# A change to a kernel

A Trainium2 kernel in raw Bass. Each change is traced through the code before it is run; then its result is given, and at the end why.

## The inputs

From the reference program:

~~~python
kernel_name = 'mk_early_fusion_embed_d2_tok_img768_r4_28ceae'
~~~

The reference program's inputs, by name, type and shape:

~~~text
x: float32 [32, 3, 96, 96]
x_txt: int32 [32, 128]
mask_BS_i2_0: int32 [32, 128]
L0_tok_W_repr: float32 [5, 3]
L0_tok_b_repr: float32 [5]
L0_tok_W_proj: float32 [5, 192, 256]
L0_tok_b_proj: float32 [5, 192]
L0_txt_token_table: float32 [8000, 192]
L0_txt_segm_table: float32 [3, 192]
L0_attn_Wqkv: float32 [576, 192]
L0_attn_Wproj: float32 [192, 192]
L0_attn_Wv: float32 [16, 256]
L0_attn_bv: float32 [16]
L0_ffn_gate_weight: float32 [8, 192]
L0_ffn_w1: float32 [8, 192, 768]
L0_ffn_b1: float32 [8, 768]
L0_ffn_w2: float32 [8, 768, 192]
L0_ffn_b2: float32 [8, 192]
L1_attn_Wq: float32 [192, 192]
L1_attn_bq: float32 [192]
L1_attn_Wk: float32 [192, 192]
L1_attn_bk: float32 [192]
L1_attn_Wv: float32 [192, 192]
L1_attn_bv: float32 [192]
L1_attn_Wo: float32 [192, 192]
L1_attn_bo: float32 [192]
L1_attn_rel_emb: float32 [65, 16]
L1_ffn_gate_w: float32 [8, 192]
L1_ffn_gate_b: float32 [8]
L1_ffn_W1: float32 [8, 192, 192]
L1_ffn_B1: float32 [8, 192]
L1_ffn_W3: float32 [8, 192, 192]
L1_ffn_B3: float32 [8, 192]
L1_ffn_W2: float32 [8, 96, 192]
L1_ffn_B2: float32 [8, 192]
L1_ffn_Ws1: float32 [192, 192]
L1_ffn_Bs1: float32 [192]
L1_ffn_Ws3: float32 [192, 192]
L1_ffn_Bs3: float32 [192]
L1_ffn_Ws2: float32 [96, 192]
L1_ffn_Bs2: float32 [192]
~~~

## The kernel

This version passes the check below. Parts that the changes do not touch are left out, as marked.

~~~python
from contextlib import ExitStack
import numpy as np
import concourse.bass as bass
from concourse import mybir
# ... lines 5 to 10 stand in the diff
B = 32
NI = 36
NT = 128
T = NI + NT
S = B * T
D = 192
G = 2
GF = D // G
NH = 12
HG = NH // G
HS = D // NH
EPS = 1e-5
SCALE = 0.25
TR = 84
T0 = (0, 80)
# ... lines 26 to 31 left out
def staged(eng, main, parts):
# ... lines 33 to 44 left out
    with eng.Fori(1, B // 2 - 1) as pair:
# ... lines 46 to 59 left out
def rows_of(h, b, j, n):
    return h[bass.ds(b * T + T0[j], n), :]
@stage
def build_attention0(nc, h_in, h_out, c):
    with ExitStack() as ctx:
        def sb(name, shape):
            return ctx.enter_context(nc.sbuf_tensor("a0_" + name, shape, F32))
        def ps(name, shape):
            return ctx.enter_context(nc.psum_tensor("a0_" + name, shape, F32))
        def sem(name):
            return nc.alloc_semaphore(name="a0_" + name)
# ... lines 71 to 83 left out
        half = sb("half", [TR, 2])
# ... lines 85 to 130 left out
        p_c = p_q[0:GF, 0, 0:G * T].rearrange("p (g t) -> p g t", g=G)
# ... lines 132 to 180 left out
        def _(sp):
            sp.wait_ge(cleared, 1)
            for dst, src in consts:
                sp.dma_start(dst, src).then_inc(const_in, 16)
# ... lines 185 to 201 left out
        def _(pool):
# ... lines 203 to 206 left out
            nc.gpsimd.memset(half[:], -0.5).then_inc(cleared, 1)
# ... lines 208 to 212 left out
            def root(b, p):
# ... lines 214 to 217 left out
                nc.gpsimd.tensor_tensor(rstd[:], var_eps[:], half[:], ALU.pow).then_inc(rstd_ready, 1)
                pool.wait_ge(rstd_ready, b + 1)
                nc.gpsimd.tensor_tensor(shift[:], minus[:], rstd[:], ALU.mult).then_inc(shift_ready, 1)
            def sums(b, tail, sets, summed, diag):
                nc.gpsimd.tensor_tensor(sets[:, :, 0:10], tail[:, :, 15:160:16], one[:], ALU.mult).then_inc(summed, 1)
                pool.wait_ge(summed, 4 * b + 1)
                nc.gpsimd.tensor_tensor(sets[:, :, 10:15], sets[:, :, 0:10:2], sets[:, :, 1:10:2], ALU.add
                                        ).then_inc(summed, 1)
                pool.wait_ge(summed, 4 * b + 2)
                nc.gpsimd.tensor_tensor(sets[:, :, 15:17], sets[:, :, 10:14:2], sets[:, :, 11:14:2], ALU.add
                                        ).then_inc(summed, 1)
                pool.wait_ge(summed, 4 * b + 3)
                nc.gpsimd.tensor_tensor(sets[:, :, 17:18], sets[:, :, 15:16], sets[:, :, 16:17], ALU.add
                                        ).then_inc(summed, 1)
                pool.wait_ge(summed, 4 * b + 4)
# ... lines 233 to 249 left out
        def _(dve):
            dve.wait_ge(const_in, 16 * len(consts))
            dve.wait_ge(cleared, 8)
            def statistics(b, p):
# ... lines 254 to 257 left out
                nc.vector.tensor_copy(carrier[:], half[:, 0:1])
                for j in range(2):
                    nc.vector.bn_aggr(mean_var[:, j, :], stats[:, j, :]).then_inc(aggr, 1)
            def scan(src, tail, scanned):
                for g in range(G):
                    nc.vector.tensor_tensor_scan(tail[:, g, :], reset[:], src[:, g, :], 0.0, ALU.mult, ALU.add
# ... lines 264 to 285 left out
            def shift_logits(b, p):
                dve.wait_ge(lg_scaled, 2 * b + 2)
                nc.vector.tensor_reduce(lmax[:], lg[:], AX, ALU.max).then_inc(lmax_ready, 1)
# ... lines 289 to 291 left out
            def sum_weights(b, p):
                dve.wait_ge(exp_done, b + 1)
                nc.vector.reduce_sum(lsum[:], ex[:], AX).then_inc(lsum_ready, 1)
# ... lines 295 to 301 left out
            def context(b, p):
# ... lines 303 to 306 left out
                nc.vector.tensor_tensor(ct[:], tail_part[:], p_c, ALU.add).then_inc(ct_ready, 1)
# ... lines 308 to 370 left out
        def _(pe):
# ... lines 372 to 394 left out
            def heads_out(b, p, r):
                g, odd = ROUNDS[r]
                wait_reuse(pe, outer_ready, NRD * b + r)
                for a in range(3):
                    for m in range(NM):
                        rows = slice(32 * m, 32 * m + 32)
                        src = qkv[p][rows, 2 + g, :] if a < 2 else qkv[p][rows, 4 + g, :]
# ... lines 402 to 493 left out
def build_attention1(nc, h_in, h_out, c, slots):
    with ExitStack() as ctx:
        def sb(name, shape):
            return ctx.enter_context(nc.sbuf_tensor("a1_" + name, shape, F32))
        def ps(name, shape):
            return ctx.enter_context(nc.psum_tensor("a1_" + name, shape, F32))
        def sem(name):
            return nc.alloc_semaphore(name="a1_" + name)
# ... lines 502 to 517 left out
        half = sb("half", [TR, 2])
# ... lines 519 to 546 left out
        p_c = ps("p_c", [128, 512])
# ... lines 548 to 593 left out
        def _(sp):
            for dst, src in consts:
                sp.dma_start(dst, src).then_inc(const_in, 16)
# ... lines 597 to 610 left out
            def clear(b, p):
                sp.dma_start(slots[bass.ds(b * PAD, PAD), :], c["pad"][bass.ds(b * PAD, PAD), :]).then_inc(slots_cleared, 16)
# ... lines 613 to 616 left out
        def _(pool):
            nc.gpsimd.memset(half[:], -0.5).then_inc(cleared, 1)
# ... lines 619 to 626 left out
            def root(b, p):
# ... lines 628 to 630 left out
                nc.gpsimd.tensor_tensor(rstd[:], var_eps[:], half[:], ALU.pow).then_inc(rstd_ready, 1)
# ... lines 632 to 653 left out
        def _(dve):
# ... lines 655 to 661 left out
            nc.vector.memset(p_c[:, NQUAD * TP:512], 1.0).then_inc(prepared, 1)
# ... lines 663 to 704 left out
            def main(b, p, place):
                for k in range(NGR):
# ... lines 707 to 709 left out
                    nc.vector.tensor_reduce(ntop[0:rows, QG * k:QG * k + n],
                                            p_s[0:rows, k % 2, 0:n * T].rearrange("p (i t) -> p i t", i=n),
                                            AX, ALU.max, negate=True).then_inc(ntop_ready, 1)
                    place((k, 1))
            def turn_sums(b, p):
                dve.wait_ge(context_done, b + 1)
                nc.vector.transpose(sums_t[:].rearrange("p a b -> p (a b)"), p_c[:]).then_inc(sums_turned, 1)
# ... lines 717 to 783 left out
        def _(pe):
# ... lines 785 to 864 left out
            def context(b, p):
# ... lines 866 to 869 left out
                for quad in range(NQUAD):
                    for j in range(2):
                        for i in range(HQ):
                            h = HQ * quad + i
                            mm = nc.tensor.matmul(
                                p_c[32 * i:32 * i + 32, quad * TP:(quad + 1) * TP], v_one[p][0:TOWN[j], j, h, :],
# ... lines 876 to 894 left out
NTILE = S // 128
CH = 4
NCH = NTILE // CH
E0 = 8
H0 = 768
M0 = H0 // 128
KEPT = 2 * S
# ... lines 902 to 904 left out
NCHK = -(-(KEPT + 8 * (PC - 1) - PC + 1) // PC)
# ... lines 906 to 909 left out
def in_pairs(eng, step):
    for p in range(2):
        step(p, p)
    with eng.Fori(1, NTILE // 2) as pair:
        for p in range(2):
            step(pair * 2 + p, p)
    step(NTILE - 1, 0)
@stage
def build_norm(nc, pre, h_in, ident_in, gate_in, t, order, more):
    with ExitStack() as ctx:
        def sb(name, shape):
            return ctx.enter_context(nc.sbuf_tensor(pre + name, shape, F32))
        def sem(name):
            return nc.alloc_semaphore(name=pre + name)
# ... lines 924 to 929 left out
        pairs = [range(i, min(i + 2, NTILE)) for i in range(0, NTILE, 2)]
# ... lines 931 to 936 left out
        half = sb("half", [128, NTILE])
# ... lines 938 to 940 left out
        loaded = sem("loaded")
        more_in = sem("more_in")
        h_loaded = [sem(f"h_loaded{k}") for k in range(len(groups))]
        half_ready = sem("half_ready")
# ... lines 945 to 955 left out
        def _(sp):
            for k, tiles in enumerate(groups):
                part = slice(tiles[0], tiles[-1] + 1)
                sp.dma_start(h[:, part, :], h_in.rearrange(order, p=128)[:, part, :]).then_inc(h_loaded[k], 16)
                if k == 0:
                    sp.dma_start(ident[:], ident_in).then_inc(loaded, 16)
                    sp.dma_start(wg[:], gate_in).then_inc(loaded, 16)
            for dst, src in more:
                sp.dma_start(dst, src).then_inc(more_in, 16)
# ... lines 965 to 967 left out
        def _(pool):
            nc.gpsimd.memset(half[:], -0.5).then_inc(half_ready, 1)
            pool.wait_ge(half_ready, 1)
            for k, tiles in enumerate(groups):
                part = slice(tiles[0], tiles[-1] + 1)
                pool.wait_ge(var_ready, k + 1)
                nc.gpsimd.tensor_tensor(rstd[:, part], var[:, part], half[:, part], ALU.pow).then_inc(rstd_ready, 1)
        @block.vector
        def _(dve):
# ... lines 977 to 1002 left out
            for k, tiles in enumerate(groups):
# ... lines 1004 to 1008 left out
            for b, tiles in enumerate(banks):
# ... lines 1010 to 1013 left out
        def _(act):
            for n, pair in enumerate(pairs):
# ... lines 1016 to 1020 left out
        def _(pe):
            pe.wait_ge(loaded, 32)
            def turn(n):
                pe.wait_ge(xn_ready, pairs[n][-1] + 1)
                wait_reuse(pe, xt_copied, n - 1)
                w = 128 * len(pairs[n])
                for k, i in enumerate(pairs[n]):
# ... lines 1028 to 1041 left out
            for n, pair in enumerate(pairs):
# ... lines 1043 to 1046 left out
def expert_softmax(nc, dve, vec, at, exp_done, logits, shifted, stat, n):
    wide = [128, NTILE, n]
    nc.vector.tensor_reduce(stat[:], logits[:], AX, ALU.max).then_inc(vec, 1)
    dve.wait_ge(vec, at + 1)
    nc.vector.tensor_tensor(shifted[:], logits[:], stat[:].unsqueeze(2).broadcast_to(wide), ALU.subtract
                            ).then_inc(vec, 1)
    dve.wait_ge(exp_done, 1)
    nc.vector.reduce_sum(stat[:], shifted[:], AX).then_inc(vec, 1)
    dve.wait_ge(vec, at + 3)
    nc.vector.reciprocal(stat[:], stat[:]).then_inc(vec, 1)
    dve.wait_ge(vec, at + 4)
    nc.vector.tensor_tensor(logits[:], shifted[:], stat[:].unsqueeze(2).broadcast_to(wide), ALU.mult
                            ).then_inc(vec, 1)
    dve.wait_ge(vec, at + 5)
    return at + 5
@stage
def build_gate0(nc, c, t):
    with ExitStack() as ctx:
        def sb(name, shape, dt=F32):
# ... lines 1066 to 1089 stand in the diff
        p_r = ctx.enter_context(nc.psum_tensor("g0_p_r", [128, 512], F32))
        p_t = ctx.enter_context(nc.psum_tensor("g0_p_t", [128, 512], F32))
        loaded = sem("loaded")
        cleared = sem("cleared")
        vec = sem("vec")
        shift_done = sem("shift_done")
        exp_done = sem("exp_done")
# ... lines 1097 to 1112 stand in the diff
            act.wait_ge(vec, 2)
# ... lines 1114 to 1146 stand in the diff
                                         ALU.mult, ALU.add).then_inc(vec, 1)
            dve.wait_ge(vec, at + 5)
            nc.vector.tensor_tensor(before[:], before[:], tie_rank[:], ALU.subtract).then_inc(vec, 1)
            dve.wait_ge(vec, at + 6)
            nc.vector.tensor_tensor(tie_rank[:], p_r[:, 0:E0 * NTILE], before[:], ALU.add).then_inc(vec, 1)
            dve.wait_ge(vec, at + 7)
            nc.vector.scalar_tensor_tensor(before[:], tie_rank[:], room[:], ties[:].rearrange("p e t -> p (e t)"),
                                           ALU.is_lt, ALU.mult).then_inc(vec, 1)
            dve.wait_ge(vec, at + 8)
            nc.vector.tensor_tensor(above[:], above[:], before[:].rearrange("p (e t) -> p e t", e=E0), ALU.add
                                    ).then_inc(vec, 1)
            dve.wait_ge(vec, at + 9)
            nc.vector.tensor_tensor(gate[:], score[:].rearrange("p e t -> p t e"),
# ... lines 1160 to 1171 stand in the diff
@stage
def build_gate1(nc, c, t):
    with ExitStack() as ctx:
        def sb(name, shape, dt=F32):
            return ctx.enter_context(nc.sbuf_tensor("g1_" + name, shape, dt))
        def sem(name):
            return nc.alloc_semaphore(name="g1_" + name)
        E, GR, ET, FAR_OFF = E1 - 1, (E1 - 1) // 2, (E1 - 1) * NTILE, 65536.0
        logits, sel, slot, rows, late = t["logits"], t["sel"], t["slot"], t["rows"], t["late"]
        prob = logits[:].rearrange("p t e -> p e t")
        shifted = sb("shifted", [128, NTILE, E])
        stat = sb("stat", [128, NTILE])
        bias = sb("bias", [128, E])
        biased = sb("biased", [128, NTILE, E])
        group = sb("group", [128, NTILE, GR])
# ... lines 1187 to 1195 left out
        lower = sb("lower", [128, 128])
# ... lines 1197 to 1199 left out
        ones = sb("ones", [128, 128])
        tot = sb("tot", [128, ET])
        before = sb("before", [128, E, NTILE])
# ... lines 1203 to 1208 left out
        low = sb("low", [128, E, NTILE])
        high = sb("high", [128, E, NTILE])
# ... lines 1211 to 1216 left out
        loaded = sem("loaded")
# ... lines 1218 to 1220 left out
        counted = sem("counted")
        vec = sem("vec")
# ... lines 1223 to 1225 left out
        def _(sp):
            sp.dma_start(bias[:], c["gate_b"].broadcast_to([128, E])).then_inc(loaded, 16)
            sp.dma_start(earlier[:], c["earlier"]).then_inc(loaded, 16)
            sp.dma_start(number[:], c["number"].broadcast_to([128, E])).then_inc(loaded, 16)
            for dst, src in ((lower[:], c["lower"]), (iota[:], c["iota"]), (starts[:], c["starts"]),
                             (dest[:], c["dest"])):
                sp.dma_start(dst, src).then_inc(table_in, 16)
        @block.gpsimd
        def _(pool):
            nc.gpsimd.memset(ones[:], 1.0).then_inc(ones_ready, 1)
        @block.tensor
        def _(pe):
# ... lines 1238 to 1241 left out
            nc.tensor.matmul(p_t[:, 0:ET], ones[:], flat, start=True, stop=True)
            nc.tensor.matmul(p_r[:, 0:ET], lower[:], flat, start=True, stop=True).then_inc(counted, 1)
# ... lines 1244 to 1248 left out
        def _(dve):
# ... lines 1250 to 1257 left out
            def ranks(x, n, out):
                a = better[:].rearrange("p t i j -> p t (i j)")[:, :, 0:n * n].rearrange("p t (i j) -> p t i j", i=n)
                q = equal[:].rearrange("p t i j -> p t (i j)")[:, :, 0:n * n].rearrange("p t (i j) -> p t i j", i=n)
                for i in range(n):
                    mine = x[:, :, i:i + 1].broadcast_to([128, NTILE, n])
                    nc.vector.tensor_tensor(a[:, :, i, :], x, mine, ALU.is_gt).then_inc(vec, 1)
                    nc.vector.tensor_tensor(q[:, :, i, :], x, mine, ALU.is_equal).then_inc(vec, 1)
# ... lines 1265 to 1273 left out
                link(nc.vector.reduce_sum(out, a, AX))
            dve.wait_ge(loaded, 48)
# ... lines 1276 to 1280 left out
            link(nc.vector.tensor_scalar(out_of_group[:], out_of_group[:], 2.0, -1e30, ALU.is_ge, ALU.mult))
            for i in range(2):
                link(nc.vector.tensor_tensor(biased[:, :, i:E:2], biased[:, :, i:E:2], out_of_group[:], ALU.add))
            for k in range(2):
                link(nc.vector.tensor_reduce(top[:], biased[:], AX, ALU.max))
                link(nc.vector.tensor_tensor(at_top[:], biased[:], top[:].unsqueeze(2).broadcast_to([128, NTILE, E]),
                                             ALU.is_equal))
                link(nc.vector.tensor_tensor(at_top[:], at_top[:], number[:].unsqueeze(1)
                                             .broadcast_to([128, NTILE, E]), ALU.mult))
                link(nc.vector.tensor_reduce(lowest[:], at_top[:], AX, ALU.min))
                link(nc.vector.tensor_tensor(hot[k][:], at_top[:], lowest[:].unsqueeze(2)
                                             .broadcast_to([128, NTILE, E]), ALU.is_equal))
# ... lines 1293 to 1299 left out
            dve.wait_ge(counted, 1)
            side(nc.vector.reduce_sum(cnt[:], p_t[:, 0:ET].rearrange("p (e t) -> p e t", e=E), AX))
            link(nc.vector.tensor_copy(tot[:], p_t[:, 0:ET]))
            flat = before[:].rearrange("p e t -> p (e t)")
            side(nc.vector.tensor_tensor(above[:], cnt[:].unsqueeze(2).broadcast_to([128, E, NTILE]),
                                         starts[:].unsqueeze(1).broadcast_to([128, E, NTILE]), ALU.is_gt))
            link(nc.vector.tensor_tensor_scan(flat, ones[:, 0:1].broadcast_to([128, ET]), tot[:], 0.0,
                                              ALU.mult, ALU.add))
            side(nc.vector.reduce_sum(n_ch[:], above[:], AX))
            link(nc.vector.tensor_tensor(flat, flat, tot[:], ALU.subtract))
            side(nc.vector.tensor_tensor_scan(end_ch[:], ones[:, 0:E], n_ch[:], 0.0, ALU.mult, ALU.add))
            link(nc.vector.tensor_tensor(pos[:], p_r[:, 0:ET].rearrange("p (e t) -> p e t", e=E), before[:], ALU.add))
            link(nc.vector.tensor_tensor(base[:], end_ch[:], n_ch[:], ALU.subtract))
            side(nc.vector.tensor_tensor(over[:], iota[:, 0:NCH1].unsqueeze(2).broadcast_to([128, NCH1, E - 1]),
                                         end_ch[:, 0:E - 1].unsqueeze(1).broadcast_to([128, NCH1, E - 1]), ALU.is_ge))
            link(nc.vector.scalar_tensor_tensor(base[:], base[:], 128.0, before[:, :, 0], ALU.mult, ALU.subtract))
            link(nc.vector.tensor_tensor(pos[:], pos[:], base[:].unsqueeze(2).broadcast_to([128, E, NTILE]), ALU.add))
            side(nc.vector.scalar_tensor_tensor(low[:], pos[:], -FAR_OFF, sel[:], ALU.add, ALU.mult))
            link(nc.vector.tensor_tensor(high[:], pos[:], sel[:], ALU.mult))
            side(nc.vector.tensor_reduce(first[:], low[:].rearrange("p e t -> p t e"), AX, ALU.min))
            link(nc.vector.tensor_reduce(last[:], high[:].rearrange("p e t -> p t e"), AX, ALU.max))
            side(nc.vector.tensor_scalar(slot[:, 0, :], first[:], FAR_OFF, None, ALU.add))
            side(nc.vector.tensor_copy(slot[:, 1, :], last[:]))
            side(nc.vector.tensor_tensor(low[:], low[:], first[:].unsqueeze(1).broadcast_to([128, E, NTILE]),
                                         ALU.is_equal))
            link(nc.vector.tensor_tensor(high[:], high[:], last[:].unsqueeze(1).broadcast_to([128, E, NTILE]),
                                         ALU.is_equal))
            side(nc.vector.tensor_tensor(low[:], low[:], prob, ALU.mult))
            link(nc.vector.tensor_tensor(high[:], high[:], prob, ALU.mult))
            side(nc.vector.reduce_sum(rows[:, :, D], low[:].rearrange("p e t -> p t e"), AX))
            side(nc.vector.reduce_sum(late[:, :, 0], high[:].rearrange("p e t -> p t e"), AX))
            side(nc.vector.tensor_copy(rows[:, :, D + 1], dest[:, 0, :]))
            side(nc.vector.tensor_copy(late[:, :, 1], dest[:, 1, :]))
            link(nc.vector.reduce_sum(chunk_f[:], over[:], AX))
            link(nc.vector.tensor_copy(t["expert"][:], chunk_f[:]))
@stage
def build_dispatch(nc, pre, w2_rows, picks, c, t, h_out, rows):
    with ExitStack() as ctx:
        def sb(name, shape, dt=F32):
            return ctx.enter_context(nc.sbuf_tensor(pre + name, shape, dt))
        def sem(name):
            return nc.alloc_semaphore(name=pre + name)
        E, ET = 8, 8 * NTILE
        gate, table, chosen = t["gate"], t["table"], t["chosen"]
        lower = sb("lower", [128, 128])
        iota = sb("iota", [128, 128])
        part = sb("part", [128, 2])
        dummy = sb("dummy", [128, SLOTS])
        starts = sb("starts", [128, MAX_CH])
        ones = sb("ones", [128, 128])
# ... lines 1350 to 1352 left out
        before = sb("before", [128, E, NTILE])
# ... lines 1354 to 1364 left out
        this = sb("this", [128, E, NTILE])
# ... lines 1366 to 1377 left out
        loaded = sem("loaded")
        cleared = sem("cleared")
        stored = sem("stored")
        vec = sem("vec")
        sel_ready = sem("sel_ready")
        counted = sem("counted")
# ... lines 1384 to 1387 left out
        consts = [(lower[:], c["lower"]), (iota[:], c["iota"]), (part[:], c["part"]), (dummy[:], c["dummy"]),
# ... lines 1389 to 1391 left out
        def _(sp):
            for dst, src in consts:
                sp.dma_start(dst, src).then_inc(loaded, 16)
# ... lines 1395 to 1403 left out
        def _(pool):
            nc.gpsimd.memset(ones[:], 1.0).then_inc(cleared, 1)
            nc.gpsimd.memset(zeros[:], 0.0).then_inc(cleared, 1)
        @block.vector
        def _(dve):
# ... lines 1409 to 1413 left out
            nc.vector.tensor_scalar(sel[:], gate[:, :, 0:E].rearrange("p t e -> p e t"), 0.0, None, ALU.is_gt
                                    ).then_inc(sel_ready, 1)
            dve.wait_ge(loaded, 16 * len(consts))
            dve.wait_ge(cleared, 2)
            dve.wait_ge(counted, 1)
            link(nc.vector.tensor_copy(tot[:], p_t[:, 0:ET]))
            flat = before[:].rearrange("p e t -> p (e t)")
            link(nc.vector.tensor_tensor_scan(flat, ones[:, 0:1].broadcast_to([128, ET]), tot[:], 0.0,
                                              ALU.mult, ALU.add))
            link(nc.vector.tensor_tensor(flat, flat, tot[:], ALU.subtract))
            link(nc.vector.reduce_sum(cnt[:], tot[:].rearrange("p (e t) -> p e t", e=E), AX))
            link(nc.vector.tensor_tensor(above[:], cnt[:].unsqueeze(2).broadcast_to([128, E, MAX_CH]),
                                         starts[:].unsqueeze(1).broadcast_to([128, E, MAX_CH]), ALU.is_gt))
            link(nc.vector.reduce_sum(n_ch[:], above[:], AX))
            link(nc.vector.tensor_tensor_scan(end_ch[:], ones[:, 0:E], n_ch[:], 0.0, ALU.mult, ALU.add))
            link(nc.vector.tensor_tensor(base[:], end_ch[:], n_ch[:], ALU.subtract))
            link(nc.vector.scalar_tensor_tensor(base[:], base[:], float(PC), before[:, :, 0], ALU.mult, ALU.subtract))
# ... lines 1431 to 1440 left out
            else:
# ... lines 1442 to 1445 left out
                for k in range(picks):
                    link(nc.vector.scalar_tensor_tensor(this[:], earlier[:], float(k), sel[:], ALU.is_equal, ALU.mult))
                    link(nc.vector.tensor_tensor(term[:], this[:], lo_all[:], ALU.mult))
                    link(nc.vector.reduce_sum(lo[:, :, k], term[:].rearrange("p e t -> p t e"), AX))
# ... lines 1450 to 1459 left out
            def step(i, p):
                wait_reuse(dve, listed, i - 1)
                for hot, x, n, ready in ((hi_hot, hi, SLOTS, hi_ready), (lo_hot, lo, 128, lo_ready)):
                    nc.vector.tensor_tensor(
                        hot[p][:], iota[:, 0:n].unsqueeze(1).broadcast_to([128, picks, n]),
                        x[:, bass.ds(i, 1), :].rearrange("p a e -> p (a e)").unsqueeze(2).broadcast_to([128, picks, n]),
                        ALU.is_equal).then_inc(ready, 1)
# ... lines 1467 to 1476 left out
        def _(act):
            act.wait_ge(loaded, 16 * len(consts))
            def step(i, p):
# ... lines 1480 to 1487 left out
        def _(pe):
            pe.wait_ge(loaded, 16 * len(consts))
# ... lines 1490 to 1493 left out
            nc.tensor.matmul(p_t[:, 0:ET], ones[:], flat, start=True, stop=True).then_inc(counted, 1)
            def step(i, p):
# ... lines 1496 to 1516 left out
def build_sparse0(nc, c, t, rows, h_out):
    with ExitStack() as ctx:
        def sb(name, shape, dt=F32):
            return ctx.enter_context(nc.sbuf_tensor("s0_" + name, shape, dt))
        def sem(name):
            return nc.alloc_semaphore(name="s0_" + name)
# ... lines 1523 to 1561 left out
        def _(pool):
# ... lines 1563 to 1581 left out
            def step(i, s):
# ... lines 1583 to 1598 left out
        def _(dve):
# ... lines 1600 to 1606 left out
            def step(i, s):
# ... lines 1608 to 1614 left out
                nc.vector.reduce_sum(gate_s[s][:], picked[:], AX).then_inc(gate_ready, 1)
# ... lines 1616 to 1637 left out
        def _(act):
            def step(i, s):
# ... lines 1640 to 1648 left out
        def _(pe):
# ... lines 1650 to 1678 left out
            def step(i, s):
# ... lines 1680 to 1692 left out
def build_shared(nc, c, t, slots):
    with ExitStack() as ctx:
        def sb(name, shape):
            return ctx.enter_context(nc.sbuf_tensor("sh_" + name, shape, F32))
        def sem(name):
            return nc.alloc_semaphore(name="sh_" + name)
# ... lines 1699 to 1731 left out
        def _(sp):
            for dst, src in ((w13[:], c["shared_w13"]), (w2[:], c["shared_w2"]), (b13[:], c["shared_b13"])):
                sp.dma_start(dst, src).then_inc(w_in, 16)
# ... lines 1735 to 1748 left out
        def _(act):
            act.wait_ge(w_in, 48)
            def step(i, n):
# ... lines 1752 to 1763 left out
        def _(dve):
            dve.wait_ge(w_in, 48)
            def step(i, n):
# ... lines 1767 to 1821 left out
def build_sparse1(nc, c, t, slots, picked, h_out):
    with ExitStack() as ctx:
        def sb(name, shape, dt=F32):
            return ctx.enter_context(nc.sbuf_tensor("s1_" + name, shape, dt))
        def sem(name):
            return nc.alloc_semaphore(name="s1_" + name)
# ... lines 1828 to 1852 left out
        kept = sem("kept")
# ... lines 1854 to 1874 left out
        summed = [sem(f"summed{i}") for i in range(len(parts))]
# ... lines 1876 to 1878 left out
        def _(sp):
            for ch in range(NPAIR):
                if ch >= NX:
                    sp.wait_ge(turned, ch - NX + 1)
                    sp.wait_ge(kept, 2 * (ch - NX) + 2)
# ... lines 1884 to 1892 left out
            for i, part in enumerate(parts):
                sp.wait_ge(summed[i], 1)
# ... lines 1895 to 1898 left out
        def _(pool):
# ... lines 1900 to 1904 left out
            for ch in range(NPAIR):
                pool.wait_ge(y_ready, ch + 1)
                pool.wait_ge(kept, 2 * ch + 2)
# ... lines 1908 to 1911 left out
            for n, i in enumerate(by_pool):
# ... lines 1913 to 1917 left out
                nc.gpsimd.tensor_tensor(h[:, part, :], h[:, part, :], back[1][:, part, :], ALU.add
                                        ).then_inc(summed[i], 1)
        @block.vector
        def _(dve):
            def keep(ch):
                dve.wait_ge(x_in[ch % NX], 16 * (ch // NX) + 16)
                nc.vector.tensor_copy(gate[:, ch, :], x[ch % NX][:, :, D]).then_inc(kept, 1)
                nc.vector.tensor_copy(dest[:, ch, :], x[ch % NX][:, :, D + 1]).then_inc(kept, 1)
# ... lines 1926 to 1945 left out
            for n, i in enumerate(by_dve):
# ... lines 1947 to 1951 left out
                nc.vector.tensor_tensor(h[:, part, :], h[:, part, :], back[1][:, part, :], ALU.add
                                        ).then_inc(summed[i], 1)
        @block.scalar
        def _(act):
# ... lines 1956 to 1959 left out
            def scale(ch):
                act.wait_ge(second_done, ch + 1)
                act.wait_ge(kept, 2 * ch + 2)
# ... lines 1963 to 1989 left out
        def _(pe):
# ... lines 1991 to 2018 left out
            def second(ch):
                pe.wait_ge(hid_copied, ch + 1)
                wait_reuse(pe, y_ready, ch - 1)
                for a in range(2):
                    mm = nc.tensor.matmul(p_y[:, ch % 2, a * D:(a + 1) * D], hid_t[ch % 2][:, a, :],
                                          w2[:, bass.ds(owner[ch, a] * D, D)], start=True, stop=True)
# ... lines 2025 to 2037 left out
def build_moe0(nc, h_in, h_out, c):
    rows = nc.dram_tensor("rows0", (S + 256, D + E0), F32, kind="Internal").ap()
    with ExitStack() as ctx:
        def sb(name, shape, dt=F32):
            return ctx.enter_context(nc.sbuf_tensor(f"f0_{name}", shape, dt))
        t = {"ident": sb("ident", [128, 128]), "table": sb("table", [128, NCHK, 4], I32),
             "chosen": sb("chosen", [128, NCHK, 8])}
        with ExitStack() as routing:
            def sb(name, shape):
                return routing.enter_context(nc.sbuf_tensor(f"f0_{name}", shape, F32))
            t.update(h=sb("h", [128, NTILE, D]), turned_logits=sb("turned_logits", [128, NTILE, 32]),
                     xt=sb("xt", [GF, G, S]), rows=sb("rows", [128, NTILE, D + E0]))
            t["gate"] = t["rows"][:, :, D:D + E0]
            t["logits"] = t["turned_logits"][:, :, 0:E0]
            build_norm(nc, "n0_", h_in, c["ident"], c["gate_w"], t, "(t p) f -> p t f", [])
            build_gate0(nc, c, t)
            build_dispatch(nc, "d0_", 128, E0, c, t, h_out, rows)
        build_sparse0(nc, c, t, rows, h_out)
def build_moe1(nc, h_in, h_out, c, slots):
    E = E1 - 1
    picked = nc.dram_tensor("picked", (2 * S + NCH1 * 128, D), F32, kind="Internal").ap()
    with ExitStack() as ctx:
        def sb(name, shape, dt=F32):
            return ctx.enter_context(nc.sbuf_tensor(f"f1_{name}", shape, dt))
        t = {"ident": sb("ident", [128, 128]), "expert": sb("expert", [128, NCH1], I32),
             "w13": sb("w13", [GF + 1, G, E * 4 * I1]), "w2": sb("w2", [I1 + 1, E * D]),
             "h": sb("h", [128, NTILE, D])}
        with ExitStack() as routing:
            def sb(name, shape, dt=F32):
                return routing.enter_context(nc.sbuf_tensor(f"f1_{name}", shape, dt))
            t.update(xt=sb("xt", [GF, G, S]), turned_logits=sb("turned_logits", [128, NTILE, 32]),
                     rows=sb("rows", [128, NTILE, D + 2]), sel=sb("sel", [128, E, NTILE]),
                     slot=sb("slot", [128, 2, NTILE], I32), late=sb("late", [128, NTILE, 2]))
# ... lines 2071 to 2089 left out
def build_embed(nc, h_out, c, token_table):
    with ExitStack() as ctx:
        def sb(name, shape, dt=F32):
            return ctx.enter_context(nc.sbuf_tensor("em_" + name, shape, dt))
        def sem(name):
            return nc.alloc_semaphore(name="em_" + name)
# ... lines 2096 to 2100 left out
        ones = sb("ones", [128, 128])
        mixed = sb("mixed", [128, CIN + 1, 2, D])
        pos = sb("pos", [NT, D])
        ids = [sb(f"ids{k}", [NT, B], I32) for k in range(2)]
        below = [sb(f"below{k}", [NT, B]) for k in range(2)]
        row = [sb(f"row{k}", [NT, B], I32) for k in range(2)]
# ... lines 2107 to 2132 left out
        def _(sp):
            for k in range(2):
                sp.dma_start(ids[k][:], c["ids"][k]).then_inc(ids_in, 16)
            for dst, src in ((wp[:], c["wp"]), (w_repr[:], c["w_repr"].broadcast_to([128, CIN * R])),
                             (b_repr[:], c["b_repr"].broadcast_to([128, R])), (b_proj[:], c["b_proj"])):
                sp.dma_start(dst, src).then_inc(w_in, 16)
# ... lines 2139 to 2149 left out
        def _(pool):
            nc.gpsimd.memset(ones[:], 1.0).then_inc(ones_ready, 1)
            pool.wait_ge(rows_ready, 2)
            for b in range(B):
                nc.gpsimd.indirect_dma_start(
                    tok[:, b, :], None, token_table[:, :], bass.IndirectOffsetOnAxis(ap=row[0][:, b:b + 1], axis=0)
                ).then_inc(gathered[b // TB], 16)
        @block.vector
        def _(dve):
            dve.wait_ge(ids_in, 32)
            for k, n in enumerate((VOCAB, NSEG)):
                nc.vector.tensor_scalar(below[k][:], ids[k][:], 0.0, float(n), ALU.is_lt, ALU.mult
# ... lines 2162 to 2166 left out
            for k, n in enumerate((VOCAB, NSEG)):
                nc.vector.tensor_scalar(row[k][:], below[k][:], 0.0, float(n - 1), ALU.max, ALU.min
# ... lines 2169 to 2185 left out
            for k in range(NSEG):
                nc.vector.tensor_scalar(is_seg[:, k, :], row[1][:], float(k), None, ALU.is_equal
# ... lines 2188 to 2200 left out
        def _(pe):
# ... lines 2202 to 2205 left out
            for i, (b0, nb) in enumerate(IT):
# ... lines 2207 to 2212 left out
                for k in range(2):
                    nc.tensor.matmul(out, ones[:, 0:nb * NI], mixed[:, CIN, k, :], start=False, stop=False)
                nc.tensor.matmul(out, ones[0:R, 0:nb * NI], b_proj[:], start=False, stop=True
                                 ).then_inc(image_done, 1)
        @block.scalar
        def _(act):
            for i, (b0, nb) in enumerate(IT):
# ... lines 2220 to 2239 left out
def by_groups(w):
    return np.ascontiguousarray(w.reshape(G, GF, -1).transpose(1, 0, 2))
def layout(x):
# ... lines 2243 to 2245 left out
    f = np.arange(GF)
    head_mask = (f[:, None] // HS == np.arange(HG)).astype(f32)
    side = x["x"].shape[-1] // 16
    pix = x["x"].reshape(B, CIN, side, 16, side, 16).transpose(1, 3, 5, 0, 2, 4)
    c["em_pix"] = pix.reshape(KI, 128, B * NI)
    c["em_wp"] = x["L0_tok_W_proj"].reshape(R, D, 2, 128).transpose(3, 2, 0, 1)
    c["em_w_repr"] = x["L0_tok_W_repr"].T.reshape(1, CIN * R)
# ... lines 2253 to 2256 left out
    c["em_segm_table"] = x["L0_txt_segm_table"].reshape(1, NSEG * D)
    even = (np.arange(D) // 2 * 2).astype(f32) / f32(D)
    angle = np.arange(NT, dtype=f32)[:, None] / np.power(f32(10000.0), even)[None, :]
    c["em_pos"] = np.where(np.arange(D) % 2 == 0, np.sin(angle), np.cos(angle)).astype(f32)
# ... lines 2261 to 2263 left out
    c["a0_wv"] = np.ascontiguousarray(x["L0_attn_Wv"].T.reshape(2, 128, HS).transpose(1, 0, 2))
    c["a0_bv"] = np.tile(x["L0_attn_bv"], HG)[:, None]
    col = np.arange(128)
# ... lines 2267 to 2272 left out
    c["a0_reset"] = np.broadcast_to((np.arange(T) % LMIN != 0).astype(f32), (GF, T))
# ... lines 2274 to 2276 left out
    c["a0_tail_rows"] = tail_rows.reshape(NG, GF)
    tok = np.arange(TR)[:, None, None] + np.array(T0)[None, :, None]
    last = np.array([r for _, r in SETS] + [-1])
    c["a0_set_mask"] = np.where(tok >= last, 0, -1e30).astype(f32)
    c["a1_ident"] = ident
    def in_quads(w):
        return np.concatenate([w, np.zeros((w.shape[0], 256 - D), f32)], axis=1).reshape(-1, 2, 128)
    c["a1_wqk"] = by_groups(np.stack([in_quads(x["L1_attn_Wq"]), in_quads(x["L1_attn_Wk"])], axis=1)
                            ).reshape(GF, G, 4, 128)
    c["a1_wv"] = by_groups(x["L1_attn_Wv"])
    wo = np.zeros((NQUAD, HQ, 2, HS, D), f32)
    wo[:, :, 0] = x["L1_attn_Wo"].reshape(NQUAD, HQ, HS, D)
    c["a1_wo"] = wo.reshape(NQUAD, 128, D).transpose(1, 0, 2)
    c["a1_bq"] = in_quads(x["L1_attn_bq"][None])[0].T
    c["a1_bk"] = in_quads(x["L1_attn_bk"][None])[0].T
    rel_emb = x["L1_attn_rel_emb"]
    ends = np.stack([rel_emb[0], rel_emb[-1]])
    c["a1_far_k"] = in_quads(np.tile(ends, (1, NH))).transpose(2, 1, 0)
    c["a1_far_q"] = np.tile(ends, (1, 8)).T
    c["a1_bv"] = x["L1_attn_bv"][None]
    c["a1_bo"] = x["L1_attn_bo"][None]
    c["a1_spread"] = (col[:, None, None] == np.arange(8)[None, :, None] * HS + col[None, None, :] % HS).astype(f32)
    c["a1_query_mask"] = (col[:, None] // HS == np.arange(TP) % QB).astype(f32)
    c["a1_head_mask"] = (col[:, None] // HS % HQ == np.arange(HQ)).astype(f32)
    far = rel_emb.shape[0] // 2
    offset = np.arange(QB)[:, None] - (np.arange(REL_W) - (REL_W - T))
# ... lines 2303 to 2311 stand in the diff
    b1 = x["L0_ffn_b1"].reshape(E0, M0, 128).transpose(0, 2, 1).reshape(E0 * 128, M0)
    c["f0_w2"] = np.concatenate([w2, b1, np.repeat(x["L0_ffn_b2"], 128, axis=0)], axis=1)
    slot_tile = np.arange(SLOTS)
    for f in ("f0_", "f1_"):
        c[f + "lower"] = np.triu(np.ones((128, 128), f32), 1)
        c[f + "iota"] = np.broadcast_to(np.arange(128, dtype=f32), (128, 128))
    c["f0_part"] = (col[:, None] + np.arange(2)).astype(f32)
    c["f0_dummy"] = (S + slot_tile % 2 * 128 + col[:, None]).astype(f32)
    c["f0_starts"] = np.broadcast_to(np.arange(MAX_CH, dtype=f32) * PC, (128, MAX_CH))
    c["f1_starts"] = np.broadcast_to(np.arange(NTILE, dtype=f32) * 128, (128, NTILE))
    c["f1_dest"] = (np.arange(2)[None, :, None] * S + col[:, None, None] * NTILE + np.arange(NTILE)).astype(f32)
    pad = np.zeros((B * PAD, D + 2), f32)
    pad[:, D + 1] = 2 * S + np.arange(B * PAD)
    c["a1_pad"] = pad
    w1, w3, w2, b1, b3, b2 = (np.concatenate([x["L1_ffn_" + a], x["L1_ffn_" + s][None]])
# ... lines 2327 to 2332 left out
    c["f1_earlier"] = np.broadcast_to(np.tril(np.ones((n // 2, n // 2), f32), -1), (128, n // 2, n // 2))
    c["f1_number"] = (np.arange(n) - n).astype(f32)[None]
    w = np.stack([w1, w3]).reshape(2, E1, G, GF, I1, 2)
    w13 = w.transpose(1, 3, 2, 0, 5, 4).reshape(E1, GF, G * 4 * I1)
    b13 = np.stack([b1, b3]).reshape(2, E1, I1, 2).transpose(1, 2, 0, 3).reshape(E1, I1, 4)
    w2 = np.concatenate([w2, b2[:, None, :]], axis=1)
    moving = np.zeros((GF + 1, G, n, 4 * I1), f32)
    moving[0:GF] = w13[:n].reshape(n, GF, G, 4 * I1).transpose(1, 2, 0, 3)
    moving[GF, G - 1] = b13[:n].transpose(0, 2, 1).reshape(n, 4 * I1)
    c["f1_w13"] = moving
    c["f1_w2"] = w2[:n].transpose(1, 0, 2)
    c["f1_shared_w13"] = w13[n].reshape(GF, G, 4, I1)
# ... lines 2345 to 2347 left out
def kernel(**inputs):
# ... lines 2349 to 2358 left out
    return r.results[0]["out"].reshape(B, T, D)
~~~

## The check

Each version is built for the chip and then run in the instruction-level simulator with its race detector on. The run must end, and the outputs must be finite and agree with the reference within bounds. A version can fail by a data race, a semaphore race, a deadlock, NaN or inf, wrong values, a read of memory that it has not written, or a refusal by the build. The simulator fills memory that was never written with NaN and refuses most reads of bytes that still belong to an earlier tile.

## Change 1, to the kernel above

~~~diff
--- before.py
+++ after.py
@@ -5,6 +5,7 @@
 F32 = mybir.dt.float32
 I32 = mybir.dt.int32
 BF16 = mybir.dt.bfloat16
+U16 = mybir.dt.uint16
 ALU = mybir.AluOpType
 ACT = mybir.ActivationFunctionType
 AX = mybir.AxisListType.X
@@ -1066,24 +1067,29 @@
             return ctx.enter_context(nc.sbuf_tensor("g0_" + name, shape, dt))
         def sem(name):
             return nc.alloc_semaphore(name="g0_" + name)
-        NP = 15
+        passes = [(0, 2 ** b, 2 ** w - 1) for b, w in ((10, 4), (6, 4), (3, 3), (0, 3))]
+        passes += [(1, 2 ** b, 15) for b in (12, 8, 4, 0)]
         logits, gate = t["logits"], t["gate"]
         shifted = sb("shifted", [128, NTILE, E0])
         stat = sb("stat", [128, NTILE])
         score = sb("score", [128, E0, NTILE])
         above = sb("above", [128, E0, NTILE])
-        tested = [sb(f"tested{v}", [128, E0, NTILE]) for v in range(3)]
+        high = sb("high", [128, E0 * NTILE], U16)
+        low = sb("low", [128, E0 * NTILE], U16)
+        low_kept = sb("low_kept", [128, E0 * NTILE], U16)
+        tested = [sb(f"tested{v}", [128, E0 * NTILE], U16) for v in range(16)]
         ties = sb("ties", [128, E0, NTILE])
         tie_rank = sb("tie_rank", [128, E0 * NTILE])
         before = sb("before", [128, E0 * NTILE])
         room = sb("room", [128, 1])
-        count = sb("count", [128, 3])
-        bits = sb("bits", [128, 3 * NP], I32)
-        bits_f = sb("bits_f", [128, 3 * NP])
-        fits = sb("fits", [128, 3])
+        count = sb("count", [128, 16])
+        grid = sb("grid", [128, 15])
+        fits = sb("fits", [128, 15])
+        passed = sb("passed", [128, 1])
+        half = [sb(f"half{v}", [128, 1]) for v in range(2)]
+        tried = sb("tried", [128, 15])
+        needed = sb("needed", [128, 1])
         found = sb("found", [128, 1], I32)
-        tried = sb("tried", [128, 3], I32)
-        kept = sb("kept", [128, 1], I32)
         ones = sb("ones", [128, 128])
         lower = sb("lower", [128, 128])
         p_c = ctx.enter_context(nc.psum_tensor("g0_p_c", [128, 512], F32))
@@ -1097,16 +1103,16 @@
         tried_ready = sem("tried_ready")
         counted = sem("counted")
         summed = sem("summed")
-        fits_ready = sem("fits_ready")
-        kept_ready = sem("kept_ready")
+        passed_ready = sem("passed_ready")
+        half_ready = sem("half_ready")
+        cut_ready = sem("cut_ready")
         found_ready = sem("found_ready")
         masks_ready = sem("masks_ready")
         ranks_done = sem("ranks_done")
         block = ctx.enter_context(nc.Block())
         @block.sync
         def _(sp):
-            for dst, src in ((bits[:], c["bits"]), (bits_f[:], c["bits_f"]), (ones[:], c["ones"]),
-                             (lower[:], c["lower"])):
+            for dst, src in ((grid[:], c["grid"]), (ones[:], c["ones"]), (lower[:], c["lower"])):
                 sp.dma_start(dst, src).then_inc(loaded, 16)
         @block.scalar
         def _(act):
@@ -1114,33 +1120,53 @@
             nc.scalar.activation(shifted[:], shifted[:], ACT.Exp).then_inc(exp_done, 1)
         @block.vector
         def _(dve):
-            dve.wait_ge(loaded, 64)
+            dve.wait_ge(loaded, 48)
             at = expert_softmax(nc, dve, vec, 0, exp_done, logits, shifted, stat, E0)
             nc.vector.tensor_copy(score[:], logits[:].rearrange("p t e -> p e t")).then_inc(vec, 1)
-            nc.vector.memset(found[:], 0).then_inc(vec, 1)
+            for v in range(2):
+                nc.vector.memset(half[v][:], 0.0)
+            nc.vector.memset(needed[:], float(KEPT)).then_inc(vec, 1)
             dve.wait_ge(vec, at + 2)
-            with dve.Fori(0, NP) as i:
-                nc.vector.tensor_tensor(tried[:], found[:].broadcast_to([128, 3]), bits[:, bass.ds(i * 3, 3)],
-                                        ALU.bitwise_or).then_inc(tried_ready, 1)
+            halves = score[:].rearrange("p e t -> p (e t)").bitcast(U16).rearrange("p (n v) -> p n v", v=2)
+            nc.vector.tensor_copy(high[:], halves[:, :, 1]).then_inc(cut_ready, 1)
+            nc.vector.tensor_copy(low[:], halves[:, :, 0]).then_inc(cut_ready, 1)
+            dve.wait_ge(cut_ready, 2)
+            for i, (part, step, n) in enumerate(passes):
+                if i > 0 and passes[i - 1][0] != part:
+                    nc.vector.tensor_scalar(tested[15][:], high[:], half[0][:], 0.0, ALU.is_gt, ALU.add,
+                                            accum_out=count[:, 15:16]).then_inc(cut_ready, 1)
+                    nc.vector.scalar_tensor_tensor(low_kept[:], high[:], half[0][:], low[:], ALU.is_equal, ALU.mult
+                                                   ).then_inc(cut_ready, 1)
+                    dve.wait_ge(cut_ready, 4)
+                if i > 0:
+                    dve.wait_ge(half_ready, i)
+                nc.vector.tensor_scalar(tried[:, 0:n], grid[:, 0:n], float(step), half[part][:], ALU.mult, ALU.add
+                                        ).then_inc(tried_ready, 1)
                 dve.wait_ge(tried_ready, i + 1)
-                for v in range(3):
-                    n = nc.vector.tensor_scalar(tested[v][:], score[:], tried[:, v:v + 1].bitcast(F32), 0.0, ALU.is_ge,
-                                                ALU.add, accum_out=count[:, v:v + 1])
-                n.then_inc(counted, 1)
+                for v in range(n):
+                    m = nc.vector.tensor_scalar(tested[v][:], (high, low_kept)[part][:], tried[:, v:v + 1], 0.0,
+                                                ALU.is_ge, ALU.add, accum_out=count[:, v:v + 1])
+                m.then_inc(counted, 1)
                 dve.wait_ge(summed, i + 1)
-                nc.vector.scalar_tensor_tensor(fits[:], p_c[:, 0:3], float(KEPT), bits_f[:, bass.ds(i * 3, 3)],
-                                               ALU.is_ge, ALU.mult).then_inc(fits_ready, 1)
-                dve.wait_ge(fits_ready, i + 1)
-                nc.vector.tensor_reduce(kept[:], fits[:], AX, ALU.max).then_inc(kept_ready, 1)
-                dve.wait_ge(kept_ready, i + 1)
-                nc.vector.tensor_tensor(found[:], found[:], kept[:], ALU.bitwise_or).then_inc(found_ready, 1)
-                dve.wait_ge(found_ready, i + 1)
+                if i > 0 and passes[i - 1][0] != part:
+                    nc.vector.tensor_scalar(needed[:], p_c[:, 15:16], -1.0, float(KEPT), ALU.mult, ALU.add
+                                            ).then_inc(cut_ready, 1)
+                    dve.wait_ge(cut_ready, 5)
+                nc.vector.tensor_scalar(fits[:, 0:n], p_c[:, 0:n], needed[:], 0.0, ALU.is_ge, ALU.add,
+                                        accum_out=passed[:]).then_inc(passed_ready, 1)
+                dve.wait_ge(passed_ready, i + 1)
+                nc.vector.scalar_tensor_tensor(half[part][:], passed[:], float(step), half[part][:], ALU.mult, ALU.add
+                                               ).then_inc(half_ready, 1)
+            dve.wait_ge(half_ready, len(passes))
+            for v in range(2):
+                nc.vector.tensor_copy(found[:].bitcast(U16)[:, 1 - v:2 - v], half[v][:]).then_inc(found_ready, 1)
+            dve.wait_ge(found_ready, 2)
             nc.vector.tensor_scalar(above[:], score[:], found[:].bitcast(F32), 0.0, ALU.is_gt, ALU.add,
                                     accum_out=count[:, 0:1]).then_inc(masks_ready, 1)
             nc.vector.tensor_scalar(ties[:], score[:], found[:].bitcast(F32), None, ALU.is_equal
                                     ).then_inc(masks_ready, 1)
             dve.wait_ge(ranks_done, 1)
-            nc.vector.tensor_scalar(room[:], p_c[:, 3:4], -1.0, float(KEPT), ALU.mult, ALU.add).then_inc(vec, 1)
+            nc.vector.tensor_scalar(room[:], p_c[:, 16:17], -1.0, float(KEPT), ALU.mult, ALU.add).then_inc(vec, 1)
             nc.vector.tensor_copy(tie_rank[:], p_t[:, 0:E0 * NTILE]).then_inc(vec, 1)
             dve.wait_ge(vec, at + 4)
             nc.vector.tensor_tensor_scan(before[:], ones[:, 0:1].broadcast_to([128, E0 * NTILE]), tie_rank[:], 0.0,
@@ -1160,12 +1186,14 @@
                                     above[:].rearrange("p e t -> p t e"), ALU.mult).then_inc(vec, 1)
         @block.tensor
         def _(pe):
-            pe.wait_ge(loaded, 64)
-            with pe.Fori(0, NP) as i:
+            pe.wait_ge(loaded, 48)
+            for i, (part, step, n) in enumerate(passes):
                 pe.wait_ge(counted, i + 1)
-                nc.tensor.matmul(p_c[:, 0:3], ones[:], count[:], start=True, stop=True).then_inc(summed, 1)
+                if i > 0 and passes[i - 1][0] != part:
+                    nc.tensor.matmul(p_c[:, 15:16], ones[:], count[:, 15:16], start=True, stop=True)
+                nc.tensor.matmul(p_c[:, 0:n], ones[:], count[:, 0:n], start=True, stop=True).then_inc(summed, 1)
             pe.wait_ge(masks_ready, 2)
-            nc.tensor.matmul(p_c[:, 3:4], ones[:], count[:, 0:1], start=True, stop=True)
+            nc.tensor.matmul(p_c[:, 16:17], ones[:], count[:, 0:1], start=True, stop=True)
             flat = ties[:].rearrange("p e t -> p (e t)")
             nc.tensor.matmul(p_r[:, 0:E0 * NTILE], lower[:], flat, start=True, stop=True)
             nc.tensor.matmul(p_t[:, 0:E0 * NTILE], ones[:], flat, start=True, stop=True).then_inc(ranks_done, 1)
@@ -2303,9 +2331,7 @@
     c["a1_rel"] = rel_emb[np.clip(offset, -far, far) + far].transpose(0, 2, 1).reshape(128, REL_W)
     c["f0_ident"] = ident
     c["f0_gate_w"] = by_groups(np.pad(x["L0_ffn_gate_weight"].T, ((0, 0), (0, 24))))
-    pairs = (4 ** np.arange(14, -1, -1)[:, None] * np.arange(1, 4)).reshape(-1)
-    c["f0_bits"] = np.broadcast_to(pairs.astype(np.int32), (128, len(pairs)))
-    c["f0_bits_f"] = np.broadcast_to(pairs.astype(f32), (128, len(pairs)))
+    c["f0_grid"] = np.broadcast_to(np.arange(1, 16).astype(f32), (128, 15))
     c["f0_ones"] = np.ones((128, 128), f32)
     c["f0_w1"] = x["L0_ffn_w1"].reshape(E0, G, GF, H0).transpose(0, 2, 1, 3).reshape(E0 * GF, G * H0)
     w2 = x["L0_ffn_w2"].reshape(E0, M0, 128, D).transpose(0, 2, 1, 3).reshape(E0 * 128, M0 * D)
~~~

### Trace

1. The hunks in order.
- Line 5: adds the dtype name `U16`.
- Declarations: `NP` and the bit tables go. `passes`, `high`, `low`, `low_kept`, 16 `tested`, `grid`, `fits[128,15]`, `passed`, `half[2]`, `tried[128,15]` and `needed` come in; `count` widens to 16.
- Semaphores: `fits_ready` and `kept_ready` go; `passed_ready`, `half_ready` and `cut_ready` come in.
- Sync: three loads instead of four.
- Vector: the loop is unrolled into 8 passes of up to 15 thresholds, first on the upper halves of the scores, then on the lower.
- Tensor: same unrolling, with an extra matmul into `p_c[:, 15:16]`; the last count moves to column 16.
- Host: `f0_grid` replaces `f0_bits` and `f0_bits_f`.

2. Loads. `loaded` now gets 3 x 16 = 48, and both `dve.wait_ge(loaded, 48)` and `pe.wait_ge(loaded, 48)` name 48. `grid` is [128,15] on both sides. Closed.

3. Space and names. S = 32 x 164 = 5248, so NTILE = 41 and E0*NTILE = 328. A U16 buffer is 656 bytes per partition; 19 of them take 12464, against 3 x 1312 = 3936 removed, so growth is about 8.5 KB. The printed large neighbours are `h` 31488, `xt` 41984, `rows` 32800 and `turned_logits` 5248; with the gate's own buffers that is near 135 KB, far from the roughly 208 KiB usable. Index 15 of `tested` and of `count` exists. The semaphore `g0_half_ready` differs by prefix from `n0_half_ready`.

4. Does the start have an unwaited write? After `expert_softmax`, at = 5. The copy of `score` brings `vec` to 6, the two `half` memsets carry no increment, and the `needed` memset brings it to 7. `dve.wait_ge(vec, at + 2)` waits for 7. The VectorE queue is strict FIFO by the Trainium skill's PSUM page, and the last memset's completion stands after the earlier two, just as the unincremented threshold tests stand behind the last one's `counted`. Then `high` and `low` are copied and `cut_ready` 2 is awaited before any use. Closed.

5. Operands. `halves` views each fp32 score as two 16-bit words; v=1 is the upper. `tensor_scalar` reads U16 and an fp32 [128,1] scalar, which the VectorE page allows with conversion on load. Products stay below 65536, exact in fp32. `accum_out` is fp32. Nothing printed makes these illegal.

6. Pass 0, by hand: part 0, step 1024, n = 15. `tried` = grid*1024 + 0, `tried_ready` 1 is awaited, 15 tests fill `count[:, 0:15]`, and the last increments `counted` to 1. PE waits for it, multiplies into `p_c[:, 0:15]`, and `summed` becomes 1. DVE waits, forms `fits` with `passed` as the sum, waits `passed_ready` 1, and then adds `passed`*1024 to `half[0]` with `half_ready` 1.

7. Pass 1: no switch, so `dve.wait_ge(half_ready, 1)` precedes the `tried` instruction that reads `half[0]`. Passes 2 (step 8, n=7... taken from `(3, 3)`) and 3 (step 1, n=7) run likewise. Pass 3 ends with the `scalar_tensor_tensor` writing `half[0]`, which makes `half_ready` 4 on completion.

8. Pass 4 is the switch: `passes[3][0]` = 0 and part = 1. What is the first instruction issued after pass 3's write of `half[0]`? The loop body opens with `nc.vector.tensor_scalar(tested[15][:], high[:], half[0][:], 0.0, ALU.is_gt, ALU.add, accum_out=count[:, 15:16])`, then the `scalar_tensor_tensor` into `low_kept`, also with `half[0][:]` as its scalar, then `dve.wait_ge(cut_ready, 4)`. Only after those stands `if i > 0: dve.wait_ge(half_ready, i)`, i = 4.

9. Does another wait order the write before those reads? The last wait ahead of the write is `dve.wait_ge(passed_ready, 4)`, which comes before the write is even issued. Nothing lies between the write and the two reads. The write of `half[0]` and its read as a per-partition scalar are adjacent on DVE with no semaphore between.

10. Does the engine's own queue close it? The VectorE page says that DRAIN does not make a same-engine read-after-write safe, and measured exactly a [P,1] value used as the next op's scalar operand being read stale. Every other such dependency in this function has a wait, for example on `tried_ready`, `passed_ready`, `cut_ready` 5 for `needed`, or `found_ready`. The suspicion holds: an unordered write and read of `half[0]`.

11. Remaining places. PE at pass 4 waits `counted` 5, which stands after `count[:, 15:16]` was awaited. Its two matmuls go to disjoint columns; each start overwrites its own columns and clears only bits, not data, so column 15 survives. DVE reads `p_c[:, 15:16]` after `summed` 5, writes `needed`, and waits `cut_ready` 5.

12. Arithmetic. The upper half of a probability is at most 0x3F80 = 16256, under 2^14, so the 14 bits of 4+4+3+3 suffice. In the low part every tried value is at least 1, so zeros in `low_kept` for other words never count. `passed` counts a monotone series, so adding `passed`*step is the correct digit.

13. End. `half_ready` 8 is awaited; v=0 writes word 1 and v=1 writes word 0 of `found`; `found_ready` 2 is awaited. `vec` goes on to 8 and 9 and `at + 4` = 9 matches. `p_c[:, 16:17]` is written before it is read after `ranks_done`. These close.

14. Weighing. Counts, space and arithmetic hold. The one fault is the turn from the upper to the lower half: `half[0]` is read by two instructions before the wait on `half_ready` 4, which stands a few lines too late. It is present on every run, since the pass list is static. The race detector is expected to report it, before any value is compared.

Verdict before the run: it fails with a data race (chance of passing: 5 in 100).

### Result

The version failed with a data race.

~~~text
RaceCondition: Single-core race (core 0)
READ(g0_half0) without proper synchronization with prior op WRITE(g0_half0) which is DVE instruction #1049, but this READ is only synchronized with DVE instructions through #1048.
Prior Instruction I-2990 : DVE TensorScalarPtr wait:S[g0_passed_ready]>=4 out=[dt.float32@g0_half0_set:[[1, 128], [1, 1]]] in=[dt.float32@g0_passed_set:[[1, 128], [1, 1]], 1, dt.float32@g0_half0_set:[[1, 128], [1, 1]]] op0=AluOpType.mult reverse0=False op1=AluOpType.add reverse1=False apply_transpose=False is_tensor_scalar_addr=False is_scalar_tensor_tensor=True is_tensor_tensor_scan=False negate_second_output=False  update:S[g0_half_ready]++1
Current Instruction I-2991 : DVE TensorScalarPtr out=[dt.uint16@g0_tested15_set:[[328, 128], [1, 328]], dt.float32@g0_count_set+15:[[16, 128], [1, 1]]] in=[dt.uint16@g0_high_set:[[328, 128], [1, 328]], dt.float32@g0_half0_set:[[1, 128], [1, 1]], 0] op0=AluOpType.is_gt reverse0=False op1=AluOpType.add reverse1=False apply_transpose=False is_tensor_scalar_addr=False is_scalar_tensor_tensor=False is_tensor_tensor_scan=False negate_second_output=False  update:S[g0_cut_ready]++1
~~~

## Trying a fix

Steps 8 to 10 found it. The prior instruction I-2990, DVE #1049, is pass 3's write of `half[0]`, raising `g0_half_ready`; the current I-2991 writes `tested[15]`, synchronized only through #1048. The existing `dve.wait_ge(half_ready, i)` must precede both switch reads, so moving it suffices.

~~~diff
--- before.py
+++ after.py
@@ -1133,4 +1133,6 @@
             dve.wait_ge(cut_ready, 2)
             for i, (part, step, n) in enumerate(passes):
+                if i > 0:
+                    dve.wait_ge(half_ready, i)
                 if i > 0 and passes[i - 1][0] != part:
                     nc.vector.tensor_scalar(tested[15][:], high[:], half[0][:], 0.0, ALU.is_gt, ALU.add,
@@ -1139,6 +1141,4 @@
                                                    ).then_inc(cut_ready, 1)
                     dve.wait_ge(cut_ready, 4)
-                if i > 0:
-                    dve.wait_ge(half_ready, i)
                 nc.vector.tensor_scalar(tried[:, 0:n], grid[:, 0:n], float(step), half[part][:], ALU.mult, ALU.add
                                         ).then_inc(tried_ready, 1)
~~~

At pass 4 the wait for `half_ready` 4 now stands before both reads of `half[0]`; the other passes keep their order. Four earlier updates supply that count, so no deadlock arises, and no space or semaphore total changes. The remaining risk is a fault hidden behind the first: the reads of `p_c` column 15 after a second start in its bank, or the 16-bit writes into `found`. Both appear sound, so a pass is likely. Chance of passing: 88 in 100.

The patched version passed the check.

The pass bears out that the misplaced wait was the only fault this check reports; the patched version was not run on a chip. The patch cures the fault: both reads of `half[0]` at the switch now follow the completed write. The wait count and the number of waits are unchanged, and no part of the change is given up.

## Why change 1 failed

The rule is in the message and on the Trainium skill's VectorE page: a VectorE read of what the preceding VectorE instruction wrote needs synchronization, since queue order is not enough. Before the change, `dve.wait_ge(found_ready, i + 1)` closed each trip, so the carried value was complete before the next trip read it.

The result on a chip could be wrong too: that page measured on trn2 a `[P,1]` statistic from `tensor_reduce`, used as the next op's scalar operand, read stale in every trial. This exact pair was not run on a chip; a stale `half[0]` would likely give a wrong count in column 15 and, through it, a wrong `needed`.

The trace in hindsight. Steps 8 to 10 decided it.

Step 4's argument, that the last memset's increment covers the earlier two, is supported by the patched version, which keeps those lines and passed. The pass likewise supports the operands of step 5, the PSUM columns of step 11 and the space of step 3. The run showed no second fault.

To carry over. When an unrolled loop gains a branch at a phase change, check that each read in the branch of a value carried from the previous trip stands after the wait for that value's write, even when writer and reader are both on VectorE.
